# A change to a kernel

A Trainium2 kernel in raw Bass. Each change is traced through the code before it is run; then its result is given, and at the end why.

## The inputs

From the reference program:

~~~python
kernel_name = 'mk_lm_tower_d2_tok_ids256_r4_7c9a2e'
~~~

The reference program's inputs, by name, type and shape:

~~~text
x: int32 [64, 256]
L0_tok_emb_table: float32 [256, 64]
L0_tok_W1: float32 [64, 128]
L0_tok_b1: float32 [64]
L0_tok_W2: float32 [64, 64]
L0_tok_b2: float32 [64]
L0_tok_gamma: float32 [64]
L0_tok_beta: float32 [64]
L0_attn_x_mix: float32 [6, 64]
L0_attn_W_r: float32 [64, 64]
L0_attn_W_k: float32 [64, 64]
L0_attn_W_v: float32 [64, 64]
L0_attn_W_o: float32 [64, 64]
L0_attn_A_w: float32 [64, 64]
L0_attn_B_w: float32 [64, 64]
L0_attn_b_w: float32 [64]
L0_attn_A_a: float32 [64, 64]
L0_attn_B_a: float32 [64, 64]
L0_attn_b_a: float32 [64]
L0_attn_A_g: float32 [64, 128]
L0_attn_B_g: float32 [128, 64]
L0_attn_k_k: float32 [64]
L0_attn_k_a: float32 [64]
L0_attn_r_k: float32 [64]
L0_attn_gn_w: float32 [64]
L0_attn_gn_b: float32 [64]
L0_ffn_gamma: float32 [64]
L0_ffn_beta: float32 [64]
L0_ffn_Wr: float32 [64, 8]
L0_ffn_br: float32 [8]
L0_ffn_W1: float32 [8, 64, 128]
L0_ffn_b1: float32 [8, 128]
L0_ffn_W2: float32 [8, 128, 64]
L0_ffn_b2: float32 [8, 64]
L1_attn_qkv_w: float32 [64, 192]
L1_attn_qkv_b: float32 [192]
L1_attn_proj_w: float32 [64, 64]
L1_attn_proj_b: float32 [64]
L1_ffn_W_gat: float32 [64, 16]
L1_ffn_att_src: float32 [4, 4]
L1_ffn_att_dst: float32 [4, 4]
L1_ffn_b_gat: float32 [16]
L1_ffn_ln_gamma: float32 [16]
L1_ffn_ln_beta: float32 [16]
L1_ffn_W1: float32 [4, 64, 128]
L1_ffn_b1: float32 [4, 128]
L1_ffn_W2: float32 [4, 128, 64]
L1_ffn_b2: float32 [4, 64]
L1_ffn_edge_index: int32 [2, 262144]
~~~

## The kernel

This version passes the check below. Parts that the changes do not touch are left out, as marked.

~~~python
from contextlib import ExitStack
import numpy as np
import concourse.bass as bass
from concourse import mybir
ALU=mybir.AluOpType; ACT=mybir.ActivationFunctionType; AX=mybir.AxisListType
F32=mybir.dt.float32; I32=mybir.dt.int32; U32=mybir.dt.uint32; BF16=mybir.dt.bfloat16
P=128; D=64; M=16384; NT=M//P; EPS=1e-5
HALVES=[(0,slice(0,D)),(1,slice(D,P))]
GI=16
AI=32
T=256; C=64; NC=T//C; LANES=2; ITERS=64//2//LANES
DECAY=-0.6065306597126334
PE_STEPS="xg h0 proj glin vtok zz ss BKt At gtk bon G1 G2 L p2 x2 p4 x4 p8 x8 EE MKV E2 Z0 Z1 W W1T Sp0 O0 U1 Sp1 O1 U2 Sp2 O2 U3 O3 yT wo".split()
ACT_STEPS="h0s xs V th za sgt tw ta sq e1 e2 e3 lnk rn BKs Ats gts bons p2s p4s p8s EEs MKVs E2s Z0s W1Ts S1 S2 S3 Os osq lnv rstd yTs".split()
DVE_STEPS="oneh sg w cs cm a kq ssm kn A R b0 B t1 kp K rk g1 g2 l o d1 d2 d4 d8 Z1 W U1 U2 U3 mu oc var on gw gb bv ob og h".split()
# ... lines 16 to 19 left out
NE=262144; EC=NE//P
# ... lines 21 to 24 left out
ROW=24
# ... lines 26 to 29 left out
        self.ps=banks; self.pe=pe; self.act=act; self.dve=dve; self.first=first
# ... lines 31 to 33 left out
def network():
    steps=[("x",1<<b,1<<lv if lv<LOC else 0) for lv in range(1,LOC+1) for b in range(lv-1,-1,-1)]
    for j in range(1,XL+1):
        steps+=[("sign",j,0),("move",2*j-1,0)]+[("x",16<<b,0) for b in range(j-1,-1,-1)]
        steps+=[("move",2*j,0)]+[("x",1<<b,0) for b in range(LOC-1,-1,-1)]
    return steps
def prog(nc, x, embT_d, w1T_d, tb1_d, w2T_d, rows_d, proj_d, wv_d, ag_d, lora_d, bg_d, wo_d, cols_d,
         gam_d, wr_d, br_d, w1_d, b1_d, w2_d, b2_d, qkv_d, proj1_d, wg_d, att_d, lw1_d, lb1_d, lw2_d, lb2_d, fin_d, edges, out):
    with ExitStack() as ctx:
        sb=lambda n,s,d=F32: ctx.enter_context(nc.sbuf_tensor(n,s,d))
        pt=lambda n,s,d=F32: ctx.enter_context(nc.psum_tensor(n,s,d))
        sem=lambda n: ctx.enter_context(nc.semaphore(n))
# ... lines 46 to 52 stand in the diff
        def bump(off,end):
            at=[off]
            def take(shape,dt=F32):
                n=int(np.prod(shape)); n=n if dt!=BF16 else (n+1)//2
                v=arena[:,at[0]:at[0]+n]; at[0]+=n
                assert at[0]<=end,(at[0],end)
                if dt!=F32: v=v.bitcast(dt)
                if len(shape)==2: v=v.rearrange("p (a b) -> p a b",b=shape[1])
                if len(shape)==3: v=v.rearrange("p (a b c) -> p a b c",b=shape[1],c=shape[2])
                return v
            take.at=at
            return take
# ... lines 65 to 67 left out
        thr=sb("node_thresholds",[P,NT],I32); frow=sb("row_firsts_all",[P,P]); piv=sb("pivots",[P,RC//64]); prevk=sb("previous_row_last",[P,1])
        r1=sb("search_a",[P,NT]); r2=sb("search_b",[P,NT]); r3=sb("search_c",[P,NT]); idx1=sb("pivot_row_idx",[P,NT],I32); idx2=sb("key_block_idx",[P,NT],I32)
        endp=sb("end_pos",[P,NT]); startp=sb("start_pos",[P,NT]); none_=sb("no_edges",[P,NT]); sidx=sb("start_idx",[P,NT],I32); eidx=sb("end_idx",[P,NT],I32)
        zrow=sb("zero_word",[1,1]); rowk=sb("row_flags",[P,8]); rowi=sb("row_ints",[P,8],I32); fidx=sb("first_end_idx",[P,1],I32); didx=sb("first_dst_idx",[P,1],I32)
        sorting=bump(S0,TOTAL); K=[sorting([RC]),sorting([RC])]
        late=bump(A0,C0); gidx=late([RC],I32); cont=late([RC]); neg=late([RC]); nodeG=late([NT,ROW]); esf=late([NT,4])
        rowx=late([3,20]); crow=late([2,20]); fixr=late([ROW]); fixw=late([2,4]); dst0=late([ROW]); cT=late([5,P]); cM=late([P+1]); cS=late([P+1]); zfill=bump(11400,C0)([512])
        land2=bump(D0,TOTAL)([NT,32]); land3=bump(A0,C0)([NT,64]); same=bump(3*RC,C0)([RC])
        strm=bump(C0,D0); adx=strm([RC,4]); rch=strm([NB*CW,ROW]).rearrange("p (s c) f -> p s c f",s=NB)
        ee=strm([CW,4]); mm_=strm([CW+1,4]); xe=strm([2*CW,4]).rearrange("p (k c) f -> p k c f",k=2); carry=strm([2,ROW])
        s_ld=sem("edges_loaded"); s_const=sem("constants_ready"); s_v=sem("dve_step"); s_key=sem("keys_ready")
        s_sd=sem("sort_block_ready"); s_st=sem("sort_block_stored"); s_sl=sem("sort_block_loaded")
        s_ks=sem("keys_stored"); s_fr=sem("row_firsts_loaded"); s_i2=sem("search_indices_ready"); s_l2=sem("pivots_gathered"); s_l3=sem("blocks_gathered")
        s_eps=sem("end_positions_ready"); s_ep=sem("end_positions_stored"); s_epl=sem("start_positions_loaded"); s_zf=sem("zeros_for_terms_ready"); s_zs=sem("terms_zeroed")
        s_gi=sem("gather_indices_ready"); s_ads=sem("dst_terms_scattered"); s_adl=sem("dst_terms_loaded"); s_d0=sem("first_dst_gathered")
        s_gat=[sem(f"gathered_{k}") for k in range(NB)]; s_sum=sem("sums_ready"); s_sst=[sem(f"sums_stored_{k}") for k in range(NB)]
        s_xa=sem("exp_arguments_ready"); s_xd=sem("exp_done"); s_ct=sem("carry_ready"); s_cp=sem("carry_transposed"); s_ca=sem("carry_exp_arguments"); s_ce=sem("carry_exp_done")
        s_fg=sem("first_ends_gathered"); s_fw2=sem("first_ends_ready"); s_fs=sem("first_ends_scattered"); s_eg=[sem(f"ends_gathered_{g}") for g in range(NT//32)]
        s_na=sem("node_exp_arguments"); s_ne=sem("node_exp_done")
        front=bump(A0,S0)
# ... lines 88 to 93 left out
        tab=front([2,2*D]); tm=front([2,D]); tst=front([4])
        embT=front([256])[0:D]; w1T=front([D])[0:D]; w2T=front([D])[0:D]; tb1=front([1])[0:D]; hT=front([256])[0:D]
# ... lines 96 to 99 left out
        s_tv=sem("table_variance")
        early=bump(front.at[0],S0); dst_i=early([EC],I32); src_i=early([EC],I32)
        L=[]
        for l in range(LANES):
            B=Lane(PS[4*l:4*l+4],sem(f"pe_step_{l}"),sem(f"act_step_{l}"),sem(f"dve_step_{l}"),1); L.append(B)
            B.ld=sem(f"tokens_loaded_{l}"); B.tk=front([512],I32)
            B.oneh=front([2,512]); B.x=front([257]); B.h0=front([4,D]); B.th=front([T]); B.za=front([T])
            B.sg=front([2,T]); B.w=front([T]); B.a=front([T]); B.cs=front([T]); B.e1=front([T])
            B.e2=front([T]); B.e3=front([T]); B.kq=front([T]); B.kp=front([T])
# ... lines 109 to 115 left out
        s_w=sem("weights_loaded"); s_c=sem("masks_ready"); s_cb=sem("masks_copied"); s_prep=sem("weights_ready");
        s_t=sem("table_matmul"); s_ta=sem("table_act"); s_tt=sem("table_ready"); s_out=sem("out_stored"); s_z=sem("zeros_ready"); s_g=sem("pool_chain")
        col=lambda n: cols[:,COLS.index(n):COLS.index(n)+1]
        STEPS=dict(pe=PE_STEPS,act=ACT_STEPS,dve=DVE_STEPS)
        def mk(eng,me):
            def wait(l,i,*names):
                for e,st,sm in (("pe",PE_STEPS,L[l].pe),("act",ACT_STEPS,L[l].act),("dve",DVE_STEPS,L[l].dve)):
                    at=[st.index(nm.split(":")[1]) for nm in names if nm.split(":")[0]==e]
                    if at: eng.wait_ge(sm,i*len(st)+max(at)+(2 if e=="dve" else 1))
                if me=="pe": nc.tensor.ldweights(zero_b[:,:],tile_position=(0,0))
            return wait
        def c4(t): return t.rearrange("p (c t) -> p c t",c=4)
# ... lines 128 to 134 stand in the diff
        iot=sb("iota8",[P,8]); iot_i=sb("iota8_i",[P,8],I32); mk_i=sb("mask_iota",[P,2],I32); mkf=sb("mask_iota_f",[P,2])
        eps=sb("eps",[P,1])
        xn=bump(C0,D0)([NT,D])
        sq=bump(C0+8192,D0)([NT,D])
        lst=sb("ln_stat",[P,4,NT])
        s_la=sem("norm_to_act"); s_lb=sem("norm_from_act"); s_lc=sem("norm_log")
        def lanes(pref,n,banks,first=0):
            return [Lane(PS[l*banks:(l+1)*banks],sem(f"{pref}_pe_{l}"),sem(f"{pref}_act_{l}"),sem(f"{pref}_dve_{l}"),first) for l in range(n)]
        big=bump(A0,C0); xTa=big([NT//2,P])
        take=bump(C0+8192,D0)
        GC=NT//2; lgs=take([GC,8]); t8=take([GC,8]); q0=take([GC,8]); q1=take([GC,8]); lg2=take([GC,8])
        m1=take([GC]); m2=take([GC]); i1=take([GC]); dd0=take([GC]); w12=take([2,GC]); iom=take([8])
        wfa=take([NT+4,8]); gT=take([8,512])
# ... lines 148 to 158 stand in the diff
            B.PT=take([4,P]); B.mx=take([8]); B.rs=take([8]); B.o=take([D]); B.oT=take([P])
        GL=lanes("gat",2,4,first=1); take=bump(C0+8192,D0)
        for B in GL:
            B.xs=take([4,D]); B.xT=take([512]); B.tm=take([4,16])
        YL=lanes("ffn1",2,4,first=1); take=bump(D0,D0+5130)
        for B in YL:
            B.xT=take([512]); B.hT=take([2,512]); B.ys=take([2,512])
        s_xst=[sem("xT_stored_0"),sem("xT_stored_1")]; s_tst=[sem("table_stored_0"),sem("table_stored_1")]
        s_xld=[sem("xT_loaded_0"),sem("xT_loaded_1")]; s_yst=[[sem(f"y{q}_stored_{l}") for l in range(2)] for q in range(2)]
        s_fw=sem("layer0_weights_loaded"); s_w2=sem("layer1_weights_loaded"); s_one=sem("ones_rows_ready")
        def need(eng,B,steps,i,*names,gate=False):
            for e,sm in (("pe",B.pe),("act",B.act),("dve",B.dve)):
# ... lines 171 to 178 left out
        GT=32; NG=NT//GT
        fa_=bump(C0,C0+8192)
# ... lines 181 to 186 left out
        ends=bump(C0+8192+NB*CW*ROW+2048,D0)([NT,ROW])
        fy=bump(S0,TOTAL); yb=[fy([8,4*D]),fy([8,4*D])]
        s_th=sem("gate_difference_ready"); s_tw=sem("gate_tanh_ready"); s_yl=[sem("y_loaded_0"),sem("y_loaded_1")]; s_yu=sem("y_used"); s_fn=sem("tokens_ready"); s_fv=sem("final_variance"); s_fl=sem("final_log"); s_fr2=sem("final_rstd")
        s_fin=sem("final_rows_loaded"); s_ya=sem("y_added")
# ... lines 191 to 193 left out
        sums3=sums_d.rearrange("(p c) f -> p c f",p=P)
        x4=xTd.rearrange("(n p) t -> p n t",p=D); y4=yd.rearrange("(n p) (q f) -> p n q f",p=P,q=2)
        @block.sync
        def _(sp):
# ... lines 198 to 201 left out
            for q,(d,s) in enumerate([(embT[:,:],embT_d),(w1T[:,:],w1T_d),(w2T[:,:],w2T_d),(tb1[:,:],tb1_d),(rows[:,:,:],rows_d),
# ... lines 203 to 210 left out
                    sp.wait_ge(s_st,16*n)
                    sp.dma_start(K[1-k].rearrange("p (q l) -> p q l",l=16),sortx).then_inc(s_sl,16)
            sp.wait_ge(s_sd,2*XL+1)
            sp.dma_start(keys2,K[0]).then_inc(s_ks,16)
            sp.dma_start(piv_d,piv[:,:]).then_inc(s_ks,16)
            with nc.allow_non_contiguous_dma(reason="one word per row"):
                sp.dma_start(first_d.unsqueeze(1),piv[:,0:1]).then_inc(s_ks,16)
            sp.dma_start(ep_d[0:1].unsqueeze(0),zrow[:,:]).then_inc(s_ep,16)
            sp.wait_ge(s_ks,48)
            sp.dma_start(frow[:,:],first_d.unsqueeze(0).broadcast_to((P,P))).then_inc(s_fr,16)
            with nc.allow_non_contiguous_dma(reason="one word per row"):
                sp.dma_start(prevk[1:P,:],keys2[0:P-1,RC-1:RC]).then_inc(s_fr,16)
# ... lines 223 to 231 stand in the diff
            with nc.allow_non_contiguous_dma(reason="node order"):
                sp.dma_start(ep_d[1:M+1].rearrange("(t q) -> q t",q=P),endp[:,:]).then_inc(s_ep,16)
                sp.wait_ge(s_ep,32)
                sp.dma_start(startp[:,:],ep_d[0:M].rearrange("(t q) -> q t",q=P)).then_inc(s_epl,16)
            x4=xTd.rearrange("(n p) t -> p n t",p=D)
            t4=tbl.rearrange("(n p) f -> p n f",p=P)
            sp.wait_ge(s_zf,1)
            sp.dma_start(ad_e.rearrange("(p a b) f -> p a (b f)",p=P,a=16),zfill.unsqueeze(1).broadcast_to((P,16,512))).then_inc(s_zs,16)
            with sp.Fori(0,GI) as i:
                for l in range(2):
                    need(sp,GL[l],G_STEPS,i,"act:xTs")
                    sp.dma_start(x4[:,bass.ds(i*2+l,1),:],GL[l].xT[0:D].unsqueeze(1)).then_inc(s_xst[l],16)
# ... lines 244 to 247 left out
            def y_load(i):
                for l in range(2):
                    if i: need(sp,YL[l],Y_STEPS,i-1,"pe:h3")
                    sp.dma_start(YL[l].xT[0:D].unsqueeze(1),x4[:,i*2+l:i*2+l+1,:]).then_inc(s_xld[l],16)
# ... lines 252 to 257 left out
            sp.wait_ge(s_ads,16*NT)
            sp.dma_start(adx,ad_e.rearrange("(p c) f -> p c f",p=P)).then_inc(s_adl,16)
# ... lines 260 to 273 left out
            with sp.Fori(1,NT//16) as i:
                y_in(i,False)
            sp.wait_ge(s_fn,1)
            sp.dma_start(out.rearrange("(n p) f -> p n f",p=P), H[:,:,:]).then_inc(s_out,16)
            sp.wait_ge(s_out,16)
        @block.gpsimd
        def _(pool):
            G=nc.gpsimd; n=[0]
            def lk(ins):
                n[0]+=1; ins.then_inc(s_g,1); pool.wait_ge(s_g,n[0])
            lk(G.iota(rowp_i[:,:], pattern=[[0,1]], base=0, channel_multiplier=1))
            lk(G.iota(sgn_i[:,:], pattern=[[0,8]], base=0, channel_multiplier=1))
            lk(G.iota(thr[:,:], pattern=[[P,NT]], base=1, channel_multiplier=1))
            lk(G.memset(zrow[:,:],0.0)); lk(G.memset(prevk[:,:],0.0))
            G.memset(zero_b[:,:],0.0).then_inc(s_const,1)
            pool.wait_ge(s_const,1)
            lk(G.iota(iot_i[:,:],pattern=[[1,8]],base=0,channel_multiplier=0))
            lk(G.iota(mk_i[:,:],pattern=[[0,2]],base=0,channel_multiplier=1))
            G.memset(ones_f[:,:],1.0).then_inc(s_mc,1)
            pool.wait_ge(s_mc,1)
            lk(G.memset(raw[:,:,:],0.0))
            lk(G.memset(graw[:,:,:],0.0)); lk(G.memset(wo[:,:,:],0.0)); G.memset(lora[:,:,:],0.0).then_inc(s_z,1)
            pool.wait_ge(s_z,1)
            lk(G.iota(ip_i[:,:],pattern=[[P,2]],base=0,channel_multiplier=1))
            lk(G.memset(onesblk[:,:],0.0));
            lk(G.memset(flag[:,:],1.0))
            lk(G.memset(onesblk[0:D,0:D],1.0)); lk(G.memset(onesblk[D:P,D:P],1.0))
            lk(G.memset(flag.rearrange("p (c t) -> p c t",c=NC)[:,:,0:1],0.0))
            aff=lambda o,pat,mult,base,op: G.affine_select(out=o,in_=ones_f[0:o.shape[0],0:64] if len(o.shape)==2 and o.shape[1]==64 else ones_f[:,:],compare_op=op,fill=0.0,base=base,pattern=pat,channel_multiplier=mult)
# ... lines 303 to 306 left out
            lk(G.iota(jb_i[:,:],pattern=[[1,4],[0,16]],base=0,channel_multiplier=0))
            G.iota(pb_i[:,:],pattern=[[0,1]],base=0,channel_multiplier=1).then_inc(s_c,1)
# ... lines 309 to 311 left out
            G.memset(zfill,0.0).then_inc(s_zf,1)
            pool.wait_ge(s_i2,1)
            for t in range(NT):
                G.indirect_dma_start(out=land2[:,t,:],out_offset=None,in_=piv_d,in_offset=bass.IndirectOffsetOnAxis(ap=idx1[:,t:t+1],axis=0)).then_inc(s_l2,16)
            pool.wait_ge(s_i2,2)
            for t in range(NT):
                G.indirect_dma_start(out=land3[:,t,:],out_offset=None,in_=keysb,in_offset=bass.IndirectOffsetOnAxis(ap=idx2[:,t:t+1],axis=0)).then_inc(s_l3,16)
            pool.wait_ge(s_gi,1); pool.wait_ge(s_zs,16)
            for i in range(GI):
                for l in range(2):
                    need(pool,GL[l],G_STEPS,i,"dve:rd")
                    for t in range((i*2+l)*4,(i*2+l)*4+4):
                        G.indirect_dma_start(out=ad_e,out_offset=bass.IndirectOffsetOnAxis(ap=sidx[:,t:t+1],axis=0),
                            in_=nodeG[:,t,20:24],in_offset=None,bounds_check=NE-1,oob_is_err=False).then_inc(s_ads,16)
            ended(pool,GL,G_STEPS,GI)
            for l in range(2): pool.wait_ge(s_tst[l],16*GI)
            G.indirect_dma_start(out=dst0,out_offset=None,in_=tbl,in_offset=bass.IndirectOffsetOnAxis(ap=didx[:,0:1],axis=0)).then_inc(s_d0,16)
            for j in range(NCH):
                if j>=NB: pool.wait_ge(s_sst[j%NB],16*(j//NB))
                for c in range(CW):
                    G.indirect_dma_start(out=rch[:,j%NB,c,:],out_offset=None,in_=tbl,
                        in_offset=bass.IndirectOffsetOnAxis(ap=gidx[:,j*CW+c:j*CW+c+1],axis=0)).then_inc(s_gat[j%NB],16)
            for k in range(NB): pool.wait_ge(s_sst[k],16*len(range(k,NCH,NB)))
            G.indirect_dma_start(out=fixr,out_offset=None,in_=sums_d,in_offset=bass.IndirectOffsetOnAxis(ap=fidx[:,0:1],axis=0)).then_inc(s_fg,16)
            pool.wait_ge(s_fw2,1)
            G.indirect_dma_start(out=sums_d,out_offset=bass.IndirectOffsetOnAxis(ap=fidx[:,0:1],axis=0),in_=fixr,in_offset=None).then_inc(s_fs,16)
            pool.wait_ge(s_fs,16)
            for t in range(NT):
                G.indirect_dma_start(out=ends[:,t,:],out_offset=None,in_=sums_d,in_offset=bass.IndirectOffsetOnAxis(ap=eidx[:,t:t+1],axis=0)).then_inc(s_eg[t//GT],16)
        @block.tensor
        def _(pe):
            mm=lambda o,a,b,st=True,sp_=True: nc.tensor.matmul(o,a,b,start=st,stop=sp_,skip_group_check=True)
            ps0=L[0].ps
            pe.wait_ge(s_w,16*16)
            mm(ps0[0][0:D,0:256],w1T[:,:],embT[:,:]).then_inc(s_t,1)
            pe.wait_ge(s_ta,1)
            for v in range(2):
                r=mm(ps0[1][:,v*D:(v+1)*D],hT[:,v*P:(v+1)*P],w2T[:,:])
# ... lines 350 to 353 left out
            def it(i):
# ... lines 355 to 359 left out
                def xg(l,B,w):
                    w("dve:oneh")
                    for h,s in halves:
                        for v in range(2):
                            r=mm(B.ps[0][s,0:T],tab[:,v,0:D],B.oneh[:,v,h*T:(h+1)*T],v==0,v==1)
                    return r
                step(xg)
                def h0(l,B,w):
                    for t in range(4):
                        for v in range(2):
                            r=mm(B.ps[1][:,t*D:(t+1)*D],B.oneh[:,v,t*P:(t+1)*P],tab[:,v,D:2*D],v==0,v==1)
                    return r
                step(h0)
                def proj(l,B,w):
                    w("act:xs")
                    for q in range(4):
                        o=B.ps[q//2][:,(q%2)*T:(q%2+1)*T]
                        mm(o,wx[:,q,:],B.x[:,1:257],True,False); r=mm(o,ws[:,q,:],B.x[:,0:256],False,True)
                    return r
                step(proj)
                def glin(l,B,w):
                    for h,s in halves:
                        o=B.ps[2][:,h*T:(h+1)*T]
                        mm(o,gx[:,h,:],B.x[:,1:257],True,False); r=mm(o,gsf[:,h,:],B.x[:,0:256],False,True)
                    return r
                step(glin)
                def vtok(l,B,w):
                    for c in range(4):
                        for h,s in halves:
                            o=B.ps[3][s,c*D:(c+1)*D]
                            mm(o,B.x[s,1+c*D:1+c*D+D],vx[s,:],True,False); r=mm(o,B.x[s,c*D:c*D+D],vs[s,:],False,True)
                    return r
                step(vtok)
                def zz(l,B,w):
                    w("act:th","act:za")
                    mm(B.ps[1][:,0:T],lora[:,0,:],B.th[:,:]); return mm(B.ps[1][:,T:2*T],lora[:,1,:],B.za[:,:])
                step(zz)
                def ss(l,B,w):
                    w("act:sq","act:sgt")
                    return mm(B.ps[2][:,0:T],onesblk[:,:],B.sq[:,:])
                step(ss)
                def each(o,a,b,l,B):
                    for c in range(4):
                        for h,s in halves:
                            r=mm(o(c)[s],a(c)[s],b(c)[s])
# ... lines 405 to 414 left out
                def gtk(l,B,w):
                    w("dve:sg","dve:ssm")
                    for c in range(4):
                        for h,s in halves:
                            r=mm(B.ps[2][s,T+c*D:T+(c+1)*D],B.sg[:,h,c*D:(c+1)*D],bg[:,:])
                    return r
                step(gtk)
                def bon(l,B,w):
                    w("dve:rk","act:Ats")
                    for c in range(4):
                        for h,s in halves:
                            r=mm(B.ps[3][s,T+c:T+c+1],B.rk[s,c*D:(c+1)*D],col("r_k")[s])
# ... lines 427 to 496 left out
                for c in range(4):
                    if c:
                        def U(l,B,w):
                            w("act:W1Ts",f"act:S{c}")
                            for h,s in halves: r=mm(B.ps[2][s,c*D:(c+1)*D],B.W1T[s,c,:],B.S[s,c,:])
                            return r
                        step(U)
                    if c<3:
                        def Sp(l,B,w):
                            if c: w(f"dve:U{c}")
                            for h,s in halves:
                                o=B.ps[1][s,c*D:(c+1)*D]
                                mm(o,B.BK[s,0,c,:],uu(B,c)[s],True,False)
                                r=mm(o,B.BK[s,1,c,:],B.V[s,c,:],False,c==0)
                                if c: r=mm(o,idh[s],B.S[s,c,:],False,True)
                            return r
                        step(Sp)
                    def Oc(l,B,w):
                        if c==3: w("dve:U3")
                        for h,s in halves:
                            o=B.ps[3][s,c*D:(c+1)*D]
                            mm(o,B.g1[s,c,1,:],uu(B,c)[s],True,False)
                            r=mm(o,B.g2[s,c,1,:],B.V[s,c,:],False,c==0)
                            if c: r=mm(o,B.AR[s,c,1,:],B.S[s,c,:],False,True)
# ... lines 521 to 526 left out
                def wof(l,B,w):
                    w("act:yTs")
                    for t in range(2):
                        r=mm(B.ps[0][:,T+t*P:T+(t+1)*P],B.yT[:,t*P:(t+1)*P],wo[:,:,:].rearrange("p h d -> p (h d)"))
# ... lines 531 to 536 left out
            pe.wait_ge(s_mc,1); pe.wait_ge(s_fw,16*10)
            def turned(g):
# ... lines 539 to 541 left out
                r.then_inc(s_xt,1)
            def logits(g):
                pe.wait_ge(s_xs,g+1)
                for u in range(4):
                    for l,s in HALVES: r=mm(PS[(2,6)[g//8]+l][:,(4*(g%8)+u)*8:(4*(g%8)+u+1)*8],xTa[s,4*g+u,:],fwr[s,:])
                r.then_inc(s_lg,1)
            turned(0)
            for g in range(1,NK+1):
                if g<NK: turned(g)
                logits(g-1)
            for b in range(8):
                pe.wait_ge(s_gw,b//4+1)
                if b>=4: pe.wait_ge(s_ws,b-3)
                for k in range(4):
                    for u in range(4):
                        t=8*(2*b+k//2)+2*u+k%2
                        r=mm(PS[(4,5,0,1)[b%4]][32*k:32*k+32,u*P:(u+1)*P],wfa[:,t:t+4,:].rearrange("p a b -> p (a b)"),ident[:,:])
                r.then_inc(s_wt,1)
            pe.wait_ge(s_ws,8); pe.wait_ge(s_xs,NK)
            LAST=8*NK
            def hidden(l,n):
# ... lines 563 to 588 stand in the diff
                    for B in AL:
                        need(pe,B,A_STEPS,i,*names)
                        fn(B).then_inc(B.pe,1)
                def xT(B):
                    pe.wait_ge(B.dve,i*len(A_STEPS["dve"])+1)
                    return mm(B.ps[0][0:D,0:P],B.xs,ident[:,:])
                step(xT,"act:xs")
                def qkv(B):
                    for h,s in HALVES:
                        w=slice(h*D,(h+1)*D)
                        mm(B.ps[0][s,P:P+D],aw[0:D+1,0:D],B.xT[0:D+1,w])
                        mm(B.ps[0][s,P+D:2*P],aw[0:D+1,D:2*D],B.xT[0:D+1,w])
                        for _,s2 in HALVES: r=mm(B.ps[0][s2,2*P+h*D:2*P+(h+1)*D],B.xT[0:D+1,w],aw[0:D+1,2*D:3*D])
                    return r
                step(qkv,"act:xTs")
                step(lambda B: mm(B.ps[1][:,:],B.Q,B.K.rearrange("p h j -> p (h j)")),"act:q","dve:kb")
                def PT(B):
                    for g in range(4): r=mm(B.ps[1][:,g*P:(g+1)*P],B.E[:,2*g:2*g+2,:].rearrange("p a b -> p (a b)"),ident[:,:])
                    return r
                step(PT,"act:ex","dve:sb")
                def pv(B):
                    for h,s in HALVES:
                        for g in range(4):
                            r=mm(B.ps[0][s,384+g*16:384+(g+1)*16],B.PT[:,g,h*D:(h+1)*D],B.V[:,h,g*16:(g+1)*16])
                    return r
                step(pv,"act:PTs","dve:vb")
                step(lambda B: mm(B.ps[0][0:D,0:P],B.o,ident[:,:]),"dve:on")
                step(lambda B: mm(B.ps[0][:,448:512],B.oT[0:D+1],ap[0:D+1]),"act:oTs")
            ended(pe,AL,A_STEPS,AI)
            with pe.Fori(0,GI) as i:
# ... lines 619 to 622 left out
                def xT(B):
                    for t in range(4): r=mm(B.ps[0][0:D,t*P:(t+1)*P],B.xs[:,t,:],ident[:,:])
                    return r
                step(xT,"act:xs")
                def hg(B):
                    for t in range(4): r=mm(B.ps[1][:,t*16:(t+1)*16],B.xT[0:D,t*P:(t+1)*P],gw[0:D])
# ... lines 629 to 631 left out
            with pe.Fori(0,GI) as i:
                def h(e,B): return mm(B.ps[e%2][:,:],lw1[0:D,e,:],B.xT[0:D])
                def y(e,B):
                    for t in range(4): r=mm(four(B.ps[2+e//2][:,:])[:,t,(e%2)*D:(e%2+1)*D],B.hT[:,e%2,t*P:(t+1)*P],lw2[:,e,:])
                    return r
                for k,e in [("h",0),("h",1),("y",0),("h",2),("y",1),("h",3),("y",2),("y",3)]:
                    for l,B in enumerate(YL):
# ... lines 639 to 652 left out
        def _(act):
            A=nc.scalar
            act.wait_ge(s_t,1)
            A.activation(hT[:,:],L[0].ps[0][0:D,0:256],ACT.Relu,bias=tb1[:,0:1]).then_inc(s_ta,1)
# ... lines 657 to 664 left out
            for l in range(LANES): act.dma_start(L[l].tk[:,:],xr[l:l+1,:].broadcast_to((P,512))).then_inc(L[l].ld,16)
            def it(i):
# ... lines 667 to 671 left out
                for l in range(LANES):
                    wait(l,i,"dve:oneh")
                    act.dma_start(L[l].tk[:,:],xr[bass.ds((i+1)*LANES+l,1),:].broadcast_to((P,512))).then_inc(L[l].ld,16)
# ... lines 675 to 679 left out
                step(lambda B:A.activation(B.w[:,:],B.ps[1][:,0:T],ACT.Tanh,scale=0.5,bias=col("b_w2")),"pe:zz")
                step(lambda B:A.activation(B.a[:,:],B.ps[1][:,T:2*T],ACT.Tanh,scale=0.5,bias=col("b_a2")),"pe:zz")
                step(lambda B:A.activation(B.sq[:,:],B.ps[0][:,T:2*T],ACT.Square,scale=col("k_k")),"pe:proj")
                step(lambda B:A.activation(B.e1[:,:],B.cs[:,:],ACT.Exp),"dve:cs")
                step(lambda B:A.activation(B.e2[:,:],B.cm[:,:],ACT.Exp),"dve:cm")
                step(lambda B:A.activation(B.e3[:,:],B.cs[:,:],ACT.Exp,scale=-1.0),"dve:cs")
                step(lambda B:A.activation(B.rn[:,:],B.b0[:,:],ACT.Ln,scale=float(2**30)),"dve:ssm")
                step(lambda B:A.activation(B.rn[:,:],B.rn[:,:],ACT.Exp,scale=-0.5,bias=lnb[:,0:1]),"act:lnk")
# ... lines 688 to 703 left out
                step(lambda B:A.activation(B.st[:,:,2],B.st[:,:,1],ACT.Ln,scale=1.0/D,bias=lnb[:,1:2]),"dve:var")
# ... lines 705 to 711 left out
            def norm_act(k):
                for c in range(2):
# ... lines 714 to 717 left out
                    A.activation(lst[:,2,h],lst[:,1,h],ACT.Ln,scale=1.0/D,bias=eps[:,0:1]).then_inc(s_lc,1)
                    act.wait_ge(s_lc,nl[0]//2)
                    A.activation(lst[:,3,h],lst[:,2,h],ACT.Exp,scale=-0.5).then_inc(s_lb,1)
            norm_act(0); norm_act(1)
            act.wait_ge(s_fw,16*10)
            for g in range(NK):
                act.wait_ge(s_xt,g+1)
                A.activation(xTa[:,4*g:4*g+4,:].rearrange("p u t -> p (u t)"),PS[g%2][:,:],ACT.Identity,scale=fgam[:,0:1],bias=fgam[:,1:2]).then_inc(s_xs,1)
            for c in range(2):
                act.wait_ge(s_gd,c+1)
                A.activation(dd0,dd0,ACT.Tanh,scale=0.5).then_inc(s_gt,1)
                for b in range(4*c,4*c+4):
                    act.wait_ge(s_wt,b+1)
                    A.copy(gT[:,b,:],PS[(4,5,0,1)[b%4]][:,:]).then_inc(s_ws,1)
# ... lines 732 to 740 stand in the diff
                def step(fn,*names):
                    for l,B in enumerate(AL):
                        need(act,B,A_STEPS,i,*names)
                        fn(B,l).then_inc(B.act,1)
                def xs(B,l):
                    return A.copy(B.xs.unsqueeze(1),xn[:,bass.ds(i*4+l,1),:])
                step(xs)
                step(lambda B,l:A.copy(B.xT[0:D],B.ps[0][0:D,0:P]),"pe:xT")
                def q(B,l):
                    A.copy(B.Q[0:D,0:D],B.ps[0][0:D,P:P+D]); return A.copy(B.Q[D:P,D:P],B.ps[0][D:P,P:P+D])
                step(q,"pe:qkv")
                step(lambda B,l:A.activation(B.E,B.E,ACT.Exp,scale=8**-0.5),"dve:sb")
# ... lines 753 to 756 left out
            def gat(i,first):
                def step(fn,*names):
                    for l,B in enumerate(GL):
# ... lines 760 to 773 left out
            for j in range(NCH):
                for i in range(FPC*j,min(FPC*j+FPC,GI)):
                    for u in range(4):
                        for B in YL:
                            need(act,B,Y_STEPS,i,f"pe:h{u}")
                            A.activation(B.hT[:,u%2,:],B.ps[u%2][:,:],ACT.Gelu,bias=lb1[:,u:u+1]).then_inc(B.act,1)
# ... lines 780 to 785 left out
            for g in range(NG):
# ... lines 787 to 790 left out
                A.activation(F.st[:,2,:],F.st[:,1,:],ACT.Ln,scale=1.0/16,bias=eps[:,0:1]).then_inc(s_fl,1)
# ... lines 792 to 796 left out
        def _(dve):
# ... lines 798 to 830 left out
            for q,m in enumerate(["mr","mk","mw","ma"]):
# ... lines 832 to 840 left out
            bc=lambda r: rows[:,r,:].unsqueeze(1).broadcast_to((P,2,D))
            h0=tab[:,:,D:2*D]; xl=tab[:,:,0:D]
            lk(V.tensor_tensor(h0,L[0].ps[1][:,0:2*D].rearrange("p (v d) -> p v d",v=2),bc(0),ALU.add))
            def norm(dst,k):
                lk(V.tensor_reduce(tst[:,2:4],h0,AX.X,ALU.add))
                lk(V.tensor_scalar(tst[:,2:4],tst[:,2:4],1.0/D,None,ALU.mult))
                lk(V.tensor_tensor(dst,h0,tst[:,2:4].unsqueeze(2).broadcast_to((P,2,D)),ALU.subtract))
                lk(V.tensor_tensor(tm[:,:,:],dst,dst,ALU.mult))
                lk(V.tensor_reduce(tst[:,2:4],tm[:,:,:],AX.X,ALU.add))
                V.tensor_scalar(tst[:,2:4],tst[:,2:4],1.0/D,EPS,ALU.mult,ALU.add).then_inc(s_tv,1)
                dve.wait_ge(s_ta,3+2*k)
                lk(V.tensor_tensor(dst,dst,tst[:,0:2].unsqueeze(2).broadcast_to((P,2,D)),ALU.mult))
# ... lines 853 to 860 left out
            r4=lambda t,k: t.unsqueeze(1).broadcast_to((P,4)+tuple(t.shape[1:]))
            s4=lambda t: t.unsqueeze(2).broadcast_to((P,4,D))
            NET=network(); at=[0]; hold=[0.0]; src=[0]; PASS=8
            thf=thr[:,:].bitcast(F32)
            def exchange(d,up):
                x,y=K[src[0]],K[1-src[0]]
# ... lines 867 to 876 left out
            def below(t0,n,w,keys,c,out):
                lk(V.tensor_tensor(c,keys,thf[:,t0:t0+n].unsqueeze(2).broadcast_to((P,n,w)),ALU.is_lt))
                lk(V.tensor_reduce(out[:,t0:t0+n],c,AX.X,ALU.add))
            def sort_step():
                k=at[0]; at[0]+=1
                if k<len(NET):
                    kind,d,up=NET[k]
                    if kind=="x":
                        if NET[k-1][0]=="move": dve.wait_ge(s_sl,16*NET[k-1][1])
                        exchange(d,up); src[0]=1-src[0]
                    elif kind=="sign":
                        lk(V.tensor_scalar(K[1-src[0]],K[src[0]],sgm[:,d:d+1],None,ALU.mult)); src[0]=1-src[0]
                    else:
                        assert src[0]==merge_at((d+1)//2,(d+1)%2)
                        V.tensor_copy(rowbase[:,:],rowp_f[:,:]).then_inc(s_sd,1)
                        src[0]=1-src[0]
                elif k==len(NET):
                    assert src[0]==0
                    lk(V.tensor_copy(piv[:,:],K[0].rearrange("p (j k) -> p j k",k=64)[:,:,0]))
                    V.tensor_copy(rowbase[:,:],rowp_f[:,:]).then_inc(s_sd,1)
                elif k<=len(NET)+PASS:
                    t=(k-len(NET)-1)*NT//PASS; n=NT//PASS
                    dve.wait_ge(s_fr,32)
                    below(t,n,P,frow[:,:].unsqueeze(1).broadcast_to((P,n,P)),K[1].rearrange("p (t w) -> p t w",w=P),r1)
# ... lines 901 to 913 left out
            def it(i):
# ... lines 915 to 931 left out
                step(lambda B,l:V.scalar_tensor_tensor(out=B.AR[:,:,0,:],in0=c4(B.kq),scalar=-1.0,in1=c4(B.e2),op0=ALU.mult,op1=ALU.mult),"dve:kn","act:e2")
# ... lines 933 to 955 left out
                step(oc,"dve:mu")
# ... lines 957 to 965 left out
                step(lambda B,l:V.tensor_tensor(H[:,bass.ds((i*LANES+l)*4,4),:].rearrange("p (h t) d -> p h t d",t=2),B.ps[0][:,T:2*T].rearrange("p (t h d) -> p h t d",t=2,h=2),B.h0[:,:,:].rearrange("p (h t) d -> p h t d",t=2),ALU.add),"pe:wo","act:h0s")
# ... lines 967 to 975 left out
            def norm(src,dst,each=None):
                for c in range(2):
                    h=slice(c*D,(c+1)*D); row=lambda k: lst[:,k,h].unsqueeze(2).broadcast_to((P,D,D))
                    lk(V.tensor_reduce(lst[:,0,h],src[:,h,:],AX.X,ALU.add))
                    V.scalar_tensor_tensor(out=dst[:,h,:],in0=row(0),scalar=-1.0/D,in1=src[:,h,:],op0=ALU.mult,op1=ALU.add).then_inc(s_la,1)
# ... lines 981 to 983 left out
                    last=V.tensor_tensor(dst[:,h,:],dst[:,h,:],row(3),ALU.mult)
                    if each is None: lk(last)
                    else: last.then_inc(each,1); dve.wait_ge(each,c+1)
            norm(H[:,:,:],xn)
            b4=lambda t: t.unsqueeze(1).broadcast_to((P,4)+tuple(t.shape[1:]))
            norm(xn,xn,s_xn)
            V.tensor_scalar(iom,iot[:,:],-8.0,None,ALU.add)
            V.memset(wfa[:,NT:NT+4,:],0.0)
            V.tensor_copy(i2[0:D],ident[0:D,0:D]); V.tensor_copy(i2[D:P],ident[D:P,D:P])
            dve.wait_ge(s_fw,16*10)
            g8=lambda t: t.unsqueeze(2).broadcast_to((P,GC,8)); r8=lambda t: t.unsqueeze(1).broadcast_to((P,GC,8))
            for c in range(2):
                dve.wait_ge(s_lg,8*c+8)
                for l in range(2): last=V.tensor_tensor(lgs.rearrange("p (v l) e -> p v l e",l=2)[:,:,l,:],PS[(2,6)[c]+l][:,0:256].rearrange("p (t e) -> p t e",e=8),fbr.unsqueeze(1).broadcast_to((P,GC//2,8)),ALU.add)
                lk(last)
                for lv,m,q in ((lgs,m1,q0),(lg2,m2,q1)):
                    lk(V.tensor_reduce(m,lv,AX.X,ALU.max))
                    lk(V.tensor_tensor(t8,lv,g8(m),ALU.is_equal))
                    lk(V.tensor_tensor(t8,t8,r8(iom),ALU.mult))
                    lk(V.tensor_reduce(i1,t8,AX.X,ALU.min))
                    lk(V.tensor_tensor(q,r8(iom),g8(i1),ALU.is_equal))
                    if q is q0: lk(V.scalar_tensor_tensor(out=lg2,in0=q,scalar=-BIG,in1=lgs,op0=ALU.mult,op1=ALU.add))
                V.tensor_tensor(dd0,m1,m2,ALU.subtract).then_inc(s_gd,1)
                dve.wait_ge(s_gt,c+1)
                V.tensor_scalar(w12[:,0,:],dd0,0.5,0.5,ALU.mult,ALU.add)
                lk(V.tensor_scalar(w12[:,1,:],dd0,-0.5,0.5,ALU.mult,ALU.add))
                V.tensor_tensor(q0,q0,g8(w12[:,0,:]),ALU.mult)
# ... lines 1011 to 1041 stand in the diff
            lk(V.tensor_scalar(mk_i[:,0:1],mk_i[:,0:1],6,None,ALU.logical_shift_right))
            lk(V.tensor_copy(mkf[:,:],mk_i[:,:]))
            V.tensor_scalar(hmask,iot[:,:],mkf[:,1:2],None,ALU.is_equal)
            V.tensor_scalar(vmask,iot[:,0:2],mkf[:,0:1],None,ALU.is_equal)
            for B in AL:
                V.memset(B.xT[D:D+1],1.0); V.memset(B.oT[D:D+1],1.0)
                V.memset(B.Q[0:D,D:P],0.0); V.memset(B.Q[D:P,0:D],0.0).then_inc(B.dve,1)
            for B in AL: dve.wait_ge(B.dve,1)
            dve.wait_ge(s_w2,16*8)
            h8=lambda t: t.unsqueeze(2).broadcast_to((P,8,D))
            sc=lambda B: B.ps[1][:,:].rearrange("p (h j) -> p h j",h=8)
            def prepare(i):
                ki=K[0].bitcast(I32); kd=K[1].bitcast(I32)
                if i==13:
                    dve.wait_ge(s_l2,16*NT)
                    below(0,NT,32,land2,land2,r2)
# ... lines 1058 to 1061 left out
                if i==24:
                    dve.wait_ge(s_l3,16*NT)
                    below(0,NT,64,land3,land3,r3)
# ... lines 1065 to 1097 left out
            for i in range(AI):
                prepare(i)
                def step(fn,*names):
                    for l,B in enumerate(AL):
                        need(dve,B,A_STEPS,i,*names)
                        fn(B,l).then_inc(B.dve,1)
                step(lambda B,l:V.tensor_tensor(B.K,B.ps[0][:,P+D:2*P].unsqueeze(1).broadcast_to((P,8,D)),h8(hmask),ALU.mult),"act:q")
                def vb(B,l):
                    v=lambda t: t.rearrange("p (g e d) -> p g e d",g=8,e=2)
                    return V.tensor_tensor(v(B.V.rearrange("p w f -> p (w f)")),v(B.ps[0][:,2*P:3*P]),vmask.unsqueeze(1).unsqueeze(3).broadcast_to((P,8,2,8)),ALU.mult)
# ... lines 1108 to 1112 left out
                step(lambda B,l:V.tensor_tensor(B.o.rearrange("p (h d) -> p h d",h=8),B.ps[0][:,384:448].rearrange("p (h d) -> p h d",h=8),B.rs.unsqueeze(2).broadcast_to((P,8,8)),ALU.mult),"pe:pv","dve:rc")
                def hh(B,l):
                    v=H[:,bass.ds(i*4+l,1),:]
                    return V.tensor_tensor(v,v,B.ps[0][:,448:512].unsqueeze(1),ALU.add)
                step(hh,"pe:pj")
            ended(dve,AL,A_STEPS,AI)
            norm(H[:,:,:],xn)
            for B in GL: V.memset(B.tm,0.0).then_inc(B.dve,1)
            with dve.Fori(0,GI) as i:
                def step(fn,*names):
                    for l,B in enumerate(GL):
# ... lines 1124 to 1126 left out
                for k,(m,r_) in enumerate((("hgs","ms"),("hgs","md"))):
                    step(lambda B,l:V.tensor_tensor(B.tm,nodeG[:,bass.ds((i*2+l)*4,4),0:16],b4(gatt[:,k,:]),ALU.mult),"act:hgs",*(["dve:rs"] if k else []))
                    step(lambda B,l:V.tensor_reduce(nodeG[:,bass.ds((i*2+l)*4,4),16+4*k:20+4*k],B.tm.rearrange("p t (g e) -> p t g e",g=4),AX.X,ALU.add),f"dve:{r_}")
# ... lines 1130 to 1135 left out
            def bias1(i):
                for q in range(2):
                    for l,B in enumerate(YL):
# ... lines 1139 to 1143 left out
            for j in range(NCH):
# ... lines 1145 to 1160 left out
                lk(V.tensor_tensor(xe[:,0],mm_[:,0:CW,:],neg[:,cs].unsqueeze(2).broadcast_to((P,CW,4)),ALU.add))
# ... lines 1162 to 1166 left out
                lk(V.tensor_tensor(h4,h4,xe[:,1].unsqueeze(3).broadcast_to((P,CW,4,4)),ALU.mult))
# ... lines 1168 to 1174 left out
            V.tensor_copy(rowx[:,1,0:16].rearrange("p (g e) -> p g e",e=4),cr[:,20:24].unsqueeze(2).broadcast_to((P,4,4)))
            V.tensor_copy(rowx[:,1,16:20],cr[:,20:24])
            V.tensor_copy(rowx[:,2,:],rowk[:,6:7].broadcast_to((P,20))).then_inc(s_ct,1)
# ... lines 1178 to 1196 left out
            f4=lambda t: t.rearrange("p (g e) -> p g e",e=4); w4=lambda k: fixw[:,k,:].unsqueeze(2).broadcast_to((P,4,4))
# ... lines 1198 to 1203 left out
            for g in range(NG):
                F=FS[g%2]; ts=slice(g*GT,(g+1)*GT)
                E=ends[:,ts,:]; G4=nodeG[:,ts,:]
                g4=lambda t: t.rearrange("p n (g e) -> p n g e",g=4); x4_=lambda t: t.unsqueeze(3).broadcast_to((P,GT,4,4))
                r16=lambda k: fin[:,k,:].unsqueeze(1).broadcast_to((P,GT,16)); c16=lambda k: F.st[:,k,:].unsqueeze(2).broadcast_to((P,GT,16))
                e4=lambda t: t.unsqueeze(2).broadcast_to((P,GT,4))
# ... lines 1210 to 1244 left out
                for k in range(2): last=V.tensor_tensor(F.q4[:,k],iot[:,0:4].unsqueeze(1).broadcast_to((P,GT,4)),e4(F.mf2[:,:,k]),ALU.is_equal)
# ... lines 1246 to 1250 left out
                for u in range(GT//8):
                    k=g*(GT//8)+u; b=k%2
                    dve.wait_ge(s_yl[b],16*(k//2)+16)
                    V.tensor_tensor(ey(yt),ey(yb[b]),F.wf4[:,u*8:u*8+8,:].unsqueeze(3).broadcast_to((P,8,4,D)),ALU.mult).then_inc(s_yu,1)
# ... lines 1255 to 1257 left out
                    v=H[:,k*8:k*8+8,:]
# ... lines 1259 to 1261 left out
def kernel(**q):
# ... lines 1263 to 1269 left out
    rep=lambda v: _np.broadcast_to(v,(128,)+v.shape)
# ... lines 1271 to 1292 left out
~~~

## The check

Each version is built for the chip and then run in the instruction-level simulator with its race detector on. The run must end, and the outputs must be finite and agree with the reference within bounds. A version can fail by a data race, a semaphore race, a deadlock, NaN or inf, wrong values, a read of memory that it has not written, or a refusal by the build. The simulator fills memory that was never written with NaN and refuses most reads of bytes that still belong to an earlier tile.

## Change 1, to the kernel above

~~~diff
--- before.py
+++ after.py
@@ -46,7 +46,7 @@
         dram=lambda n,s,d=F32: nc.dram_tensor(n,s,d,kind="Internal").ap()
         xTd=dram("xT_d",(32*D,512)); tbl=dram("node_table",(M,ROW)); yd=dram("expert_out",(M,4*D))
         keys_d=dram("sorted_keys",(NE,)); sort_d=dram("sort_exchange",(NE,)); piv_d=dram("row_pivots",(P,RC//64)); first_d=dram("row_firsts",(P,))
-        ep_d=dram("end_positions",(M+1,)); ad_e=dram("edge_dst_terms",(NE,4)); sums_d=dram("sums_sorted",(NE,ROW))
+        ep_d=dram("end_positions",(M+1,)); gd=dram("expert_gates",(4,8,8,512)); ad_e=dram("edge_dst_terms",(NE,4)); sums_d=dram("sums_sorted",(NE,ROW))
         H=sb("h_res",[P,NT,D]); ident=sb("ident",[P,P]); ones_f=sb("ones_f",[P,P])
         A0=0; C0=12164; D0=31620; TOTAL=42300; S0=TOTAL-2*RC
         arena=sb("arena",[P,TOTAL])
@@ -128,7 +128,7 @@
         halves=HALVES
         s_mc=sem("layer_masks_ready")
         con=bump(D0+4400,S0)
-        fgam=con([2]); fwr=con([8]); fbr=con([8]); fw1=con([8,P]); fb1=con([8]); fw2=con([8,D]); fb2=con([D]); i2=con([D])
+        fgam=con([2]); fwr=con([8]); fbr=con([8]); fw1=con([8,P]); fb1=con([8]); fw2=con([8,D]); fb2=[con([4]),con([4])]; i2=con([D])
         con2=bump(D0+5130,S0)
         aw=con2([3*D]); ap=con2([D]); hmask=con2([8]); vmask=con2([2])
         gw=con2([16]); gatt=con2([2,16]); lw1=con2([4,P]); lb1=con2([4]); lw2=con2([4,D]); lb2=con2([4,D])
@@ -148,11 +148,12 @@
         FL=[]
         for l in range(2):
             B=Lane(PS[4*l:4*l+4],None,None,None,0); FL.append(B)
-            B.hT=big([2,512]); B.tm=take([2,512]); B.acc=take([512])
-            B.h,B.y=(sem(f"ffn0_{n}_{l}") for n in ("hidden","expert_out"))
-            B.ge,B.mu,B.ad=(sem(f"ffn0_{n}_{l}") for n in ("gelu","gated","added"))
+            B.hT=big([2,512]); B.acc=take([2,512]); B.tm=(take,big)[l]([2,512])
+            B.G=bump(C0+4096*l,C0+4096*l+4096)([2,4,512])
+            B.h,B.y,B.bk=(sem(f"ffn0_{n}_{l}") for n in ("hidden","expert_out","turned_back"))
+            B.ge,B.mu,B.ad,B.ha,B.gl=(sem(f"ffn0_{n}_{l}") for n in ("gelu","gated","added","result_added","gates_loaded"))
         s_xn=sem("ffn0_norm_half"); s_xt=sem("ffn0_turned"); s_xs=sem("ffn0_turned_copied"); s_lg=sem("ffn0_logits"); s_gd=sem("ffn0_gate_difference"); s_gt=sem("ffn0_gate_tanh")
-        s_gw=sem("ffn0_gates"); s_wt=sem("ffn0_gates_turned"); s_ws=sem("ffn0_gates_copied"); NK=NT//8
+        s_gw=sem("ffn0_gates"); s_wt=sem("ffn0_gates_turned"); s_ws=sem("ffn0_gates_copied"); s_gst=[sem(f"ffn0_gates_stored_{c}") for c in range(2)]; NK=NT//8
         AL=lanes("attn1",4,2,first=1); take=bump(C0+8192,D0)
         for B in AL:
             B.xs=take([D]); B.xT=take([P]); B.Q=take([P]); B.K=take([8,D]); B.V=take([2,D]); B.E=take([8,D])
@@ -223,9 +224,22 @@
             for l in range(LANES):
                 sp.wait_ge(L[l].ld,16*(ITERS+1))
                 sp.wait_ge(L[l].dve,ITERS*len(DVE_STEPS)+1); sp.wait_ge(L[l].pe,ITERS*len(PE_STEPS)); sp.wait_ge(L[l].act,ITERS*len(ACT_STEPS))
-            for dst,src in [(fgam,gam_d),(fwr,wr_d),(fbr,br_d),(fw1,w1_d),(fb1,b1_d),(fw2,w2_d)]+[(fb2[32*k:32*k+8],b2_d) for k in range(4)]:
+            for dst,src in [(fgam,gam_d),(fwr,wr_d),(fbr,br_d),(fw1,w1_d),(fb1,b1_d),(fw2,w2_d)]:
                 sp.dma_start(dst,src).then_inc(s_fw,16)
-            for B in FL: sp.wait_ge(B.ad,5*NK); sp.wait_ge(B.y,9*NK)
+            with nc.allow_non_contiguous_dma(reason="one bias per partition"):
+                for l in range(2):
+                    for h,s in HALVES: sp.dma_start(fb2[l][s],b2_d.rearrange("(q a) d -> a d q",a=2)[h^l]).then_inc(s_fw,16)
+            for c in range(2):
+                sp.wait_ge(s_ws,4*c+4)
+                for j in range(4): sp.dma_start(gd[j,:,4*c:4*c+4,:],gT[32*j:32*j+8,4*c:4*c+4,:]).then_inc(s_gst[c],16)
+            sp.wait_ge(s_xt,NK)
+            for k in range(NK):
+                for l,B in enumerate(FL):
+                    if l==0 and k%8==0: sp.wait_ge(s_gst[k//8],64)
+                    if k>=2: sp.wait_ge(B.mu,4*(k-1))
+                    for h,s in HALVES:
+                        sp.dma_start(B.G[s,k%2,:,:],gd[(k%2)*2+l].rearrange("(q a) b t -> a q b t",a=2)[h^l,:,k//2,:].unsqueeze(0).broadcast_to((D,4,512))).then_inc(B.gl,16)
+            for B in FL: sp.wait_ge(B.ha,NK); sp.wait_ge(B.y,8*NK); sp.wait_ge(B.bk,NK); sp.wait_ge(B.gl,32*NK)
             for dst,src in [(aw[0:D+1],qkv_d),(ap[0:D+1],proj1_d),(gw[0:D],wg_d),(gatt,att_d),(lw1[0:D],lw1_d),(lb1,lb1_d),(lw2,lw2_d),(lb2,lb2_d)]:
                 sp.dma_start(dst,src).then_inc(s_w2,16)
             sp.wait_ge(s_eps,1)
@@ -563,26 +577,29 @@
                 B=FL[l]; s=HALVES[l][1]
                 if n>=2: pe.wait_ge(B.ge,n-1)
                 mm(B.ps[n%2][:,:],fw1[s,n%8,:],xTa[s,4*(n//8):4*(n//8)+4,:].rearrange("p u t -> p (u t)")).then_inc(B.h,1)
-            def biased(l,k):
-                B=FL[l]; s=32*((k%2)*2+l); m=5*k
-                if m>=2: pe.wait_ge(B.mu,m-1)
-                for u in range(4): r=mm(B.ps[2+m%2][:,u*D:(u+1)*D],gT[s:s+8,k//2,u*P:(u+1)*P],fb2[s:s+8,:])
-                r.then_inc(B.y,1)
             def expert(l,n):
-                B=FL[l]; e=n%8; m=5*(n//8)+1+e//2; o=(e%2)*256
-                if e%2==0 and m>=2: pe.wait_ge(B.mu,m-1)
+                B=FL[l]; e=n%8; k=n//8; q=e//2; m=5*k+(0,1,3,4)[q]
+                if e%2==0:
+                    if q<2 and k: pe.wait_ge(B.mu,4*k-1+q)
+                    if q==2: pe.wait_ge(B.mu,4*k+2)
+                    if q==3: pe.wait_ge(B.ha,k) if k else pe.wait_ge(B.mu,1)
                 pe.wait_ge(B.ge,n+1)
-                for u in range(4): r=mm(B.ps[2+m%2][:,o+u*D:o+(u+1)*D],B.hT[:,n%2,u*P:(u+1)*P],fw2[:,e,:])
-                r.then_inc(B.y,1)
+                mm(B.ps[2+m%2][HALVES[(e%2)^l][1],:],fw2[:,e,:],B.hT[:,n%2,:]).then_inc(B.y,1)
+            def back(l,k):
+                B=FL[l]; m=5*(k+1)+2
+                pe.wait_ge(B.ad,3*k+3); pe.wait_ge(B.mu,4*k+5 if k+1<NK else 4*NK)
+                for u in range(4): r=mm(B.ps[2+m%2][:,u*D:(u+1)*D],B.acc[:,k%2,u*P:(u+1)*P],i2)
+                r.then_inc(B.bk,1)
             for n in range(2):
                 for l in range(2): hidden(l,n)
             for n in range(LAST):
-                if n%8==0:
-                    for l in range(2): biased(l,n//8)
+                if n%8==4 and n>8:
+                    for l in range(2): back(l,n//8-1)
                 for l in range(2): expert(l,n)
                 for l in range(2):
                     if n+2<LAST: hidden(l,n+2)
-            for B in FL: pe.wait_ge(B.mu,5*NK); pe.wait_ge(B.ge,LAST)
+            for l in range(2): back(l,NK-1)
+            for B in FL: pe.wait_ge(B.ha,NK); pe.wait_ge(B.ge,LAST)
             pe.wait_ge(s_w2,16*8)
             with pe.Fori(0,AI) as i:
                 def step(fn,*names):
@@ -732,9 +749,9 @@
             for n in range(8*NK):
                 for B in FL:
                     act.wait_ge(B.h,n+1)
-                    if n>=2: act.wait_ge(B.y,9*((n-2)//8)+(n-2)%8+2)
+                    if n>=2: act.wait_ge(B.y,n-1)
                     A.activation(B.hT[:,n%2,:],B.ps[n%2][:,:],ACT.Gelu,bias=fb1[:,n%8:n%8+1]).then_inc(B.ge,1)
-            for B in FL: act.wait_ge(B.ad,5*NK)
+            for B in FL: act.wait_ge(B.ha,NK)
             norm_act(2)
             s_=slice
             with act.Fori(0,AI) as i:
@@ -1011,31 +1028,30 @@
                 lk(V.tensor_tensor(q1,q1,g8(w12[:,1,:]),ALU.mult))
                 V.tensor_tensor(wfa[:,c*GC:(c+1)*GC,:],q0,q1,ALU.add).then_inc(s_gw,1)
                 dve.wait_ge(s_gw,c+1)
-            e2=lambda t: t.rearrange("p (e u d) -> p e u d",e=2,u=4)
+            def result(l,k):
+                B=FL[l]; m=5*(k+1)+2; v=H[:,8*k:8*k+8,:].rearrange("p (u a) d -> p u a d",a=2)[:,:,l,:]
+                dve.wait_ge(B.bk,k+1)
+                V.tensor_tensor(v,v,B.ps[2+m%2][:,0:256].rearrange("p (u d) -> p u d",u=4),ALU.add).then_inc(B.ha,1)
             for k in range(NK):
-                hv=[H[:,8*k:8*k+8,:].rearrange("p (u a) d -> p u a d",a=2)[:,:,l,:] for l in range(2)]
-                for l,B in enumerate(FL):
-                    dve.wait_ge(B.y,9*k+1)
-                    V.tensor_tensor(hv[l],hv[l],B.ps[2+(5*k)%2][:,0:256].rearrange("p (u d) -> p u d",u=4),ALU.add).then_inc(B.mu,1)
                 for q in range(4):
-                    m=5*k+1+q
+                    m=5*k+(0,1,3,4)[q]
+                    if q==2 and k:
+                        for l in range(2): result(l,k-1)
                     for l,B in enumerate(FL):
-                        w=wfa[:,8*k:8*k+8,2*q:2*q+2].rearrange("p (u a) e -> p a e u",a=2)[:,l].unsqueeze(3).broadcast_to((P,2,4,D))
-                        dve.wait_ge(B.y,9*k+2*q+3)
-                        if q==0 and k: dve.wait_ge(B.ad,5*k)
-                        V.tensor_tensor(e2(B.tm[:,q%2,:] if q else B.acc),e2(B.ps[2+m%2][:,:]),w,ALU.mult).then_inc(B.mu,1)
+                        dve.wait_ge(B.y,8*k+2*q+2)
+                        if q==0:
+                            dve.wait_ge(B.gl,32*k+32)
+                            if k>=2: dve.wait_ge(B.bk,k-1)
+                        if q==1 and k: dve.wait_ge(B.ad,3*k)
+                        if q==3: dve.wait_ge(B.ad,3*k+1)
+                        V.scalar_tensor_tensor(out=B.tm[:,q%2,:] if q else B.acc[:,k%2,:],in0=B.ps[2+m%2][:,:],scalar=fb2[l][:,q:q+1],in1=B.G[:,k%2,q,:],op0=ALU.add,op1=ALU.mult).then_inc(B.mu,1)
                     if q:
                         for l,B in enumerate(FL):
-                            dve.wait_ge(B.mu,m+1)
-                            if q>1: dve.wait_ge(B.ad,5*k+q-1)
-                            V.tensor_tensor(B.acc,B.acc,B.tm[:,q%2,:],ALU.add).then_inc(B.ad,1)
-                for l,B in enumerate(FL):
-                    dve.wait_ge(B.ad,5*k+3)
-                    V.tensor_tensor(B.acc[:,0:256],B.acc[:,0:256],B.acc[:,256:512],ALU.add).then_inc(B.ad,1)
-                for l,B in enumerate(FL):
-                    dve.wait_ge(B.ad,5*k+4)
-                    V.tensor_tensor(hv[l],hv[l],B.acc[:,0:256].rearrange("p (u d) -> p u d",u=4),ALU.add).then_inc(B.ad,1)
-            for B in FL: dve.wait_ge(B.ad,5*NK); dve.wait_ge(B.y,9*NK); dve.wait_ge(B.ge,8*NK)
+                            dve.wait_ge(B.mu,4*k+q+1)
+                            if q>1: dve.wait_ge(B.ad,3*k+q-1)
+                            V.tensor_tensor(B.acc[:,k%2,:],B.acc[:,k%2,:],B.tm[:,q%2,:],ALU.add).then_inc(B.ad,1)
+            for l in range(2): result(l,NK-1)
+            for B in FL: dve.wait_ge(B.ha,NK); dve.wait_ge(B.y,8*NK); dve.wait_ge(B.ge,8*NK)
             norm(H[:,:,:],xn)
             V.memset(eps[:,:],EPS)
             lk(V.tensor_scalar(mk_i[:,1:2],mk_i[:,0:1],63,3,ALU.bitwise_and,ALU.logical_shift_right))
~~~

### Trace

1. The diff, in order.
 - Adds DRAM `gd` (4,8,8,512).
 - `fb2` becomes two [P,4] tiles; `i2` moves.
 - `FL` lanes: `acc` becomes [2,512], `tm` is split between `take` and `big`, `B.G` is added at C0, and semaphores `bk`, `ha`, `gl`, `s_gst` are added.
 - SP: four `fb2` loads, `gT` to `gd` stores, and a loop of gate loads into `B.G`.
 - PE: `biased` is removed, `expert` output is transposed, `back` is added.
 - ACT: `y` counts and final waits change.
 - DVE: the add, gating and result steps are rewritten with new counts.

2. Space. `take` starts at C0+8192=20356. The routing tiles use 2560+256+128+8+1056+4096=8104 words, ending at 28460. Two `acc` and one `tm` add 3072, giving 31532, and D0 is 31620. That is 88 words (352 bytes) free. `big` holds 8192+1024+1024+1024=11264, below C0=12164 and below `zfill` at 11400. `con` shrinks. The space fits.

3. Does `B.G` overwrite live data? `xn` occupies C0..C0+8192, and the two G tiles cover exactly that. Its last readers are the `turned` matmuls, and SP has `sp.wait_ge(s_xt,NK)` before the first load. The later `norm(H[:,:,:],xn)` follows DVE's wait of `gl` for 32*15+32=512, which is every load. Closed.

4. Weights. `s_fw` was 6+4 loads and is 6+2*2=10, so `16*10` holds. `b2_d.rearrange(...)[h^l]` is (64,4), matching `fb2[l][s]`. `expert` writes half `(e%2)^l`, so half h carries parity h^l; bias and gate both use `h^l`. The DVE operands are PSUM in0, SBUF in1 and a [P,1] fp32 scalar, with only one tensor from PSUM, which is legal.

5. Gate layout. `gT[32j+e,b,u*128+p]` holds tile 8*(2b+j//2)+2u+j%2. With b=k//2 and j=(k%2)*2+l this is tile 8k+2u+l, the tile that `result` adds into. `gd[j,e,b,t]` is stored and read in that order. Stores for c wait `s_ws` 4c+4, and loads at k=0 and k=8 wait `s_gst` 64, which is all four stores. Closed.

6. PSUM banks. Block k uses m=5k, 5k+1, back(k-1) at 5k+2, then 5k+3, 5k+4.
 - q=0 reuses m=5k-2, whose `mu` is 4k-1; q=1 needs 4k. Both match.
 - `back` needs 4k+1; with its argument k-1 the code waits 4(k-1)+5=4k+1.
 - q=2 needs 4k+2; q=3 needs `ha` k, or `mu` 1 when k=0.
 - The final back has m=82, bank index 0, and waits `mu` 64.
 The first use of banks 2,3,6,7 follows `s_ws` 8, hence both logits reads. The two matmuls per bank write disjoint 64-partition halves. Per the Trainium skill's PSUM page, clearing is by quadrant, so neither disturbs the other. Closed.

7. Buffers `tm`, `acc`, `hT`. `tm[1]` at q=1 waits `ad` 3k, and at q=3 waits 3k+1. `tm[0]` at q=2 is covered by the earlier 3k. `acc[k%2]` waits `bk` k-1, which is back(k-2). Adds wait `mu` 4k+q+1 and `ad` 3k+q-1. ACT waits `y` n-1 for `hT[n%2]`, matching one increment per expert. `i2`, identity in both halves, folds the two halves of `acc`.

8. Can it deadlock? At k=1, PE runs experts 8..11, then back(0), which needs `ad` 3 and `mu` 5. DVE issues both before `result(l,0)`. PE expert 14 waits `ha` 1, given before DVE's q=2 multiply. At the end back(15) needs `ad` 48 and `mu` 64, both issued before `result(l,15)`. No cycle.

9. Does `gl` identify the block whose gates landed? SP issues, for each lane and k, two copies with `.then_inc(B.gl,16)`. The only throttle is `if k>=2: sp.wait_ge(B.mu,4*(k-1))`. For k=0 and k=1 nothing stands between issues, so lane 0 has four copies in flight: two to slot 0, two to slot 1, total 64. DVE at k=0 waits `B.gl` 32. Sixteen increments from a slot 0 copy and sixteen from a slot 1 copy satisfy it, as do partial sums over all four.

10. Does queue order rescue that wait? All copies issue from SP. The Trainium skill's page on DMA bandwidth and descriptors says completion is not FIFO per issuing engine, and that two in-flight DMAs sharing one semaphore can meet a threshold before the earlier one has landed. Order on SP therefore closes nothing.

11. Does the throttle close it later? For k=2 SP waits `mu` 4, block 0's four multiplies. DVE's next q=0 wait is `gl` 64 for block 1, whose copies may still be in flight when block 2's begin; block 2's increments can fill 64. A middle trip is alike: k=8 is issued after `mu` 28 (block 6 done) while DVE may still be waiting for `gl` 256 for block 7. Only the last wait, 512, is unambiguous once all copies are issued. Elsewhere slots have a semaphore each: `s_gat[j%NB]`, `s_yl[b]`. Here one serves both slots.

12. Remaining SP end waits: `ha` 16, `y` 128, `bk` 16, `gl` 512. They precede the layer 1 loads over `con`, and every old reader is covered. ACT's `norm_act(2)` waits `ha`, which follows all `tm` and `acc` reads. Closed.

13. Weighing: arithmetic, banks, space and progress all hold. The one open point is `gl`, whose intermediate thresholds different DMAs' increments can meet from the first block on, on every schedule, because SP issues both slots back to back. The same gap also leaves the read of `B.G` unordered with its load, but the wait itself is met first. The forecast is a semaphore race on `gates_loaded`.

Verdict before the run: it fails with a semaphore race (chance of passing: 9 in 100).

### Result

The version failed with a semaphore race.

~~~text
SemaphoreRace: DVE (I-16831) waits for semaphore $173 ffn0_gates_loaded_0 >= 32, which can be met by SP (I-166) (incremented it to 16), SP (I-167) (incremented it to 32) and also by SP (I-170) (incremented it to 48), SP (I-171) (incremented it to 64): on hardware the wait may pass after either.
~~~

## Trying a fix

Step 9 found it: semaphore `$173 ffn0_gates_loaded_0` is lane 0's `B.gl`; SP I-166 and I-167 are likely slot 0's copies, I-170 and I-171 slot 1's. A repair must order each block's increments behind the earlier block's; one SP wait does so for both lanes without another semaphore.

~~~diff
--- before.py
+++ after.py
@@ -237,4 +237,5 @@
                 for l,B in enumerate(FL):
                     if l==0 and k%8==0: sp.wait_ge(s_gst[k//8],64)
+                    if k: sp.wait_ge(B.gl,32*k)
                     if k>=2: sp.wait_ge(B.mu,4*(k-1))
                     for h,s in HALVES:
~~~

Block k's two copies now start only after `B.gl` holds all 32*k earlier increments. Increments that DVE's `32*k+32` does not count are ordered behind those it counts, so the wait identifies its block and orders the `B.G` reads. The added SP wait depends only on copies already issued, whose `mu` throttles DVE satisfies from landed blocks; no cycle or space arises. A fault hidden behind the first is the main risk. Chance of passing: 85 in 100.

The patched version passed the check.

The pass confirms that, with each block's two copies landed before the same lane's next two start, every `B.gl` wait names one block; the patched version was not run on a chip. The patch cures the fault but adds more order than needed: it gives up having blocks k and k+1 of a lane in flight together, though they use different slots. Loads ahead of the multiplies remain. The code shows another way: one semaphore per slot, as in `s_yl[b]`. So a repair need not order each block's increments behind the earlier block's, as the try said it must: with a semaphore per slot, the `mu` wait already puts a slot's next copies after the DVE wait for its previous block.

## Why change 1 failed

The Trainium skill's DMA page gives the rule: completion is not FIFO per issuing engine, so copies in flight together on one semaphore can pass a wait before the earlier one has landed. Before the change no load stood here: DVE multiplied by `wfa`, which it wrote itself and waited for through `s_gw`.

A chip can be harmed: that page reports stale data from such sharing, and here DVE could multiply by gates not yet loaded (not run).

The trace in hindsight. The forecast was right, and steps 9 and 10 decided it. Step 11 holds on recount: block 8 is issued after `mu` 28 while the wait for block 7 is 256, and only 512 is free of later copies. Step 3's statement that the `turned` matmuls are the last readers of `xn` rests on left-out lines of `turned`. The unordered read of `B.G` named in step 13 is the same gap, and the patched version does not have it. That version's pass also supports, in the simulator, the closings on space, banks, gate layout and progress in steps 2 to 8: the patch leaves space, banks and layout unchanged, and its added wait brought no deadlock.

To carry over. When a change lets several DMAs share a semaphore, count how many copies can be in flight on it before the consumer's wait has passed. If increments that the wait does not count can help to reach its threshold, being ordered neither after the wait nor after the increments it counts, the wait does not show that the counted copies have landed.
